# A change to a kernel

A Trainium2 kernel in raw Bass. Each change is traced through the code before it is run; then its result is given, and at the end why.

## The inputs

From the reference program:

~~~python
kernel_name = 'mk_gnn_preln_d1_gnn_r8_3e21d9'
~~~

The reference program's inputs, by name, type and shape:

~~~text
x: float32 [12500, 256]
src: int32 [212500]
dst: int32 [212500]
edge_attr_64: float32 [212500, 64]
edge_weight: float32 [212500]
L0_gnn_w1: float32 [64, 256]
L0_gnn_b1: float32 [256]
L0_gnn_w2: float32 [256, 256]
L0_gnn_b2: float32 [256]
L0_gnn_ln_w: float32 [256]
L0_gnn_ln_b: float32 [256]
L0_gnn_wq: float32 [256, 256]
L0_gnn_bq: float32 [256]
L0_gnn_wk: float32 [256, 256]
L0_gnn_bk: float32 [256]
L0_gnn_wv: float32 [256, 256]
L0_gnn_bv: float32 [256]
L0_gnn_wo: float32 [256, 256]
L0_gnn_bo: float32 [256]
L0_gnn_gate: float32 [1]
~~~

## The kernel

This version passes the check below. Parts that the changes do not touch are left out, as marked.

~~~python
from contextlib import ExitStack
import concourse.bass as bass
from concourse import mybir
F32 = mybir.dt.float32
BF16 = mybir.dt.bfloat16
I16 = mybir.dt.int16
I32 = mybir.dt.int32
ALU = mybir.AluOpType
ACT = mybir.ActivationFunctionType
AX_X = mybir.AxisListType.X
P = 128
N = 12500
E = 212500
H = 256
NH, HD = 8, 32
NRBF = 64
EPS = 1e-5
BUCKETS = -(-N // P)
NPAD = BUCKETS * P
LAST_ROWS = N - (BUCKETS - 1) * P
SHIFT = 7
COLS = E // P
TAIL = E - COLS * P
GC = 8
GROUPS = -(-(COLS + 1) // GC)
CPAD = GROUPS * GC
BODY = 16
BODIES = GROUPS // BODY
LASTG = GROUPS - 1
LASTC = COLS - LASTG * GC
RING = 4
NOBUCKET = 200
# ... lines 33 to 39 stand in the diff
TILE_SLOTS = (3, 4, 6, 7, 9, 10, 12, 13, 14)
UNIT = 2 * P
USHIFT = 8
DEPTH = 8
UNITS = -(-((E + BUCKETS * (UNIT - 1)) // UNIT) // DEPTH) * DEPTH
SLOTS = UNITS * UNIT
FULL = E // UNIT
REC = H + 4
R_CUT, R_DST, R_LOC = H, H + 1, H + 2
TAB = 3 * H
ZROWS = 16
ZPIECES = UNIT // ZROWS
KVDEPTH = 4
MDEPTH = 4
LAG = 3
QLAG = 2
NG = 7
NGROUPS = BUCKETS // NG
def build(nc, x, src, dst, rbf, weight, w1, b1, w2, b2, ln_w, ln_b, wq, bq, wk, bk, wv, bv, wo, bo, gate, out):
    recs = nc.dram_tensor("records", [SLOTS, REC], F32).ap()
    table = nc.dram_tensor("kvx_table", [NPAD, TAB], F32).ap()
    queries = nc.dram_tensor("query_table", [NPAD, H], F32).ap()
    base = nc.dram_tensor("x_plus_h", [NPAD, H], F32).ap()
    with ExitStack() as ctx:
        def sb(name, shape, dt, stack=ctx):
            return stack.enter_context(nc.sbuf_tensor(name, shape, dt))
        def sem(name):
            return ctx.enter_context(nc.semaphore(name))
        ident = sb("ident", [P, P], F32)
        ones_bf = sb("ones_bf", [P, P], BF16)
        iota1 = sb("iota1", [P, P], F32)
        wos = sb("wos", [P, 2, H], F32)
        bparts = sb("bparts", [3, 4 * H], BF16)
        unit_bucket = sb("unit_bucket", [1, UNITS + DEPTH], I32)
        lagged_bucket = sb("lagged_bucket", [1, UNITS + 2 * DEPTH], I32)
        BQ, BKV, BO = slice(0, H), slice(H, 3 * H), slice(3 * H, 4 * H)
        prep(nc, sem, x, src, dst, rbf, weight, w1, b1, w2, b2, ln_w, ln_b, wq, bq, wk, bk, wv, bv, wo, bo,
             gate, recs, table, queries, base, ident, ones_bf, iota1, wos, bparts, unit_bucket, lagged_bucket, BQ, BKV)
        aggr = sb("aggr", [P, BUCKETS + QLAG, H], F32)
        edges(nc, sem, recs, table, queries, ident, iota1, unit_bucket, lagged_bucket, aggr)
        finish(nc, sem, base, out, ident, ones_bf, wos, bparts, aggr, BO)
def prep(nc, sem, x, src, dst, rbf, weight, w1, b1, w2, b2, ln_w, ln_b, wq, bq, wk, bk, wv, bv, wo, bo,
         gate, recs, table, queries, base, ident, ones_bf, iota1, wos, bparts, unit_bucket, lagged_bucket, BQ, BKV):
    with ExitStack() as st:
        def sb(name, shape, dt=F32):
            return st.enter_context(nc.sbuf_tensor(name, shape, dt))
        def ps(name, shape, dt=F32):
            return st.enter_context(nc.psum_tensor(name, shape, dt))
        bucket = sb("bucket", [P, CPAD], BF16)
        meta = sb("meta", [P, CPAD, 4])
        pos = sb("pos", [P, CPAD])
        eq = sb("eq", [P, 7, TMAX], BF16)
        ids = sb("ids", [P, IDS])
        tri_f = sb("tri_f", [P, P])
        ones_f = sb("ones_f", [P, P])
        count = sb("count", [P, BUCKETS])
        cut = sb("cut", [P, BUCKETS + 1])
        above = sb("above", [P, BUCKETS + 1])
        run = sb("run", [P, IDS])
# ... lines 99 to 104 stand in the diff
        end_f = sb("end_f", [P, BUCKETS])
        end_col = sb("end_col", [BUCKETS, 1])
        w1d = sb("w1d", [P, H])
        b1t = sb("b1t", [P, 2])
        w2s = sb("w2s", [P, 2, H])
        b2b = sb("b2b", [P, H])
        wqs = sb("wqs", [P, 2, H])
        wkvs = sb("wkvs", [P, 2, 2 * H])
        lnw_b = sb("lnw_b", [P, H])
        lnb_b = sb("lnb_b", [P, H])
        gate_b = sb("gate_b", [P, 1])
        mhalf = sb("mhalf", [P, NB])
        rbf_in = sb("rbf_in", [P, RING, GC * NRBF])
        rT = sb("rT", [P, 2, 4 * P])
        hid = sb("hid", [P, 2, 2, 2, 4 * P])
        rows = sb("rows", [P, RING, GC, REC])
        slot_i = sb("slot_i", [P, RING, GC], I32)
        xg = sb("xg", [P, NB, H])
        hg = sb("hg", [P, NB, H])
        stats = sb("stats", [P, NB, 6])
        mv = sb("mv", [P, 2, NB, 2])
        ve = sb("ve", [P, 2, NB])
        r0 = sb("r0", [P, 2, NB])
        r2 = sb("r2", [P, 2, NB])
        rs = sb("rs", [P, 2, NB])
        nb = sb("nb", [P, 2, NB])
        kvx = sb("kvx", [P, NB, TAB])
        qf = sb("qf", [P, NB, H])
        xnT = sb("xnT", [P, 2, P])
        early = kvx[:].rearrange("p t f -> p (t f)")
        zero = early[:, 0:ZROWS * REC]
        unit_no = early[0:BUCKETS, ZROWS * REC:ZROWS * REC + UNITS]
        src_i = early[:, ZROWS * REC + UNITS:ZROWS * REC + UNITS + CPAD].bitcast(I32)
# ... lines 138 to 143 stand in the diff
        bias_r = rows[0:3, 3].rearrange("p c f -> p (c f)")[:, 4 * H:8 * H]
        bias_p = rows[0:3, 2].rearrange("p c f -> p (c f)")[:, 0:6 * H].bitcast(BF16).rearrange("p (k n) -> p k n", k=3)
        rT_ps = ps("rT_ps", [P, 4 * P])
        hid_ps = [ps(f"hid_ps{h}", [P, 4 * P]) for h in range(2)]
        w_ps = [ps(f"w_ps{k}", [P, 2, H]) for k in range(2)]
        tq_ps = ps("tq_ps", [P, 4 * P])
        kv_ps = ps("kv_ps", [P, 4 * P])
        cs_ps = ps("cs_ps", [P, TMAX])
        s = {n: sem("a_" + n) for n in (
            "filled", "consts", "src_loaded", "edges_loaded", "params_loaded", "x_loaded",
            "bucket_ready", "meta_ready", "tallied", "counted", "v", "totals", "ends_turned", "ends_ready", "unit_ready",
            "units_found", "zeros_stored", "tails_zeroed", "bias_done",
            "compared", "scanned", "scan_waited", "settled", "placed", "placed_waited", "tail_stored",
            "rbf_turned", "rT_out", "hid_done", "hid_out", "w_done", "w_out",
            "stats_done", "stats_waited", "aggregated", "ve_done", "pow_done", "small", "h_done", "base_done", "base_stored", "z_done",
            "lnw_done", "xn_done", "xnt_ps", "xnt_sb", "kv_done", "kv_out", "q_done", "q_out", "table_stored", "q_stored")}
        rbf_loaded = [sem(f"a_rbf_loaded{q}") for q in range(RING)]
        scattered = [sem(f"a_scattered{q}") for q in range(RING)]
        rbf_v = rbf[0:COLS * P, :].rearrange("(p t) f -> p t f", p=P)
        pieces = recs.rearrange("(n s) f -> n (s f)", s=ZROWS)
        NPAR = 16 * 17
        SEGMENTS = ((0, 1), (1, 2), (2, 3), (3, 7), (7, 9), (9, 10), (10, 11), (11, 12), (12, 13))
        def bodies(eng, body):
            for lo, hi in SEGMENTS:
                if hi - lo == 1:
                    body(lo, lo)
                else:
                    with eng.Fori(lo, hi) as i:
                        body(i, lo)
        def tiles_of(batch):
            return LASTB if batch == BATCHES - 1 else NB
        block = st.enter_context(nc.Block())
        @block.sync
        def _(sp):
            sp.wait_ge(s["filled"], 3)
            for to, of, loaded in ((src_i, src, "src_loaded"), (dst_i, dst, "edges_loaded"), (wgt, weight, "edges_loaded")):
                sp.dma_start(to[:, 0:COLS], of[0:COLS * P].rearrange("(p t) -> p t", p=P)).then_inc(s[loaded], 16)
                sp.dma_start(to[0:TAIL, COLS:COLS + 1], of[COLS * P:E].rearrange("(p t) -> p t", t=1)).then_inc(s[loaded], 16)
            for to, of in ((w1d[0:NRBF, :], w1), (w1d[NRBF:P, :], w1),
                           (w2s[:], w2.rearrange("(c p) n -> p c n", p=P)), (wos[:], wo.rearrange("(c p) n -> p c n", p=P)),
                           (wqs[:], wq.rearrange("(c p) n -> p c n", p=P)),
                           (wkvs[:, :, 0:H], wk.rearrange("(c p) n -> p c n", p=P)),
                           (wkvs[:, :, H:2 * H], wv.rearrange("(c p) n -> p c n", p=P)),
                           (lnw_b[:], ln_w.partition_broadcast(P)), (lnb_b[:], ln_b.partition_broadcast(P)),
                           (b2b[:], b2.partition_broadcast(P)), (gate_b[:], gate.partition_broadcast(P)),
                           (b1t[:, 0:1], b1[0:P].rearrange("(p a) -> p a", a=1)), (b1t[:, 1:2], b1[P:H].rearrange("(p a) -> p a", a=1)),
                           (bias_f[:, 0:H], bq.partition_broadcast(3)), (bias_f[:, H:2 * H], bk.partition_broadcast(3)),
                           (bias_f[:, 2 * H:3 * H], bv.partition_broadcast(3)), (bias_f[:, 3 * H:4 * H], bo.partition_broadcast(3))):
                sp.dma_start(to, of).then_inc(s["params_loaded"], 16)
            sp.wait_ge(s["consts"], 2)
            sp.dma_start(recs[FULL * UNIT:, :].rearrange("(u n s) f -> u n (s f)", n=ZPIECES, s=ZROWS),
                         zero[0:UNITS - FULL, :].unsqueeze(1).to_broadcast([UNITS - FULL, ZPIECES, ZROWS * REC])).then_inc(s["zeros_stored"], 16)
            def load(g, q, turned):
                if turned is not None:
                    sp.wait_ge(s["rbf_turned"], turned)
                of = rbf_v[:, g * GC:(g + 1) * GC, :] if isinstance(g, int) else rbf_v[:, bass.ds(g * GC, GC), :]
                sp.dma_start(rbf_in[:, q].rearrange("p (c f) -> p c f", c=GC), of).then_inc(rbf_loaded[q], 16)
            sp.wait_ge(s["filled"], 4)
            for q in range(RING):
                load(q, q, None)
            with sp.Fori(1, GROUPS // RING - 1) as i:
                for q in range(RING):
                    load(i * RING + q, q, i * RING + q - RING + 1)
            for q in range(RING - 1):
                load(LASTG - RING + 1 + q, q, LASTG - 2 * RING + 2 + q)
            sp.wait_ge(s["rbf_turned"], LASTG - RING + 1)
            last_in = rbf_in[:, RING - 1].rearrange("p (c f) -> p c f", c=GC)
            sp.dma_start(last_in[:, 0:LASTC, :], rbf_v[:, LASTG * GC:COLS, :]).then_inc(rbf_loaded[RING - 1], 16)
            sp.dma_start(last_in[0:TAIL, LASTC, :], rbf[COLS * P:E, :]).then_inc(rbf_loaded[RING - 1], 16)
        @block.gpsimd
        def _(pool):
            pool.memset(src_i[:, COLS:CPAD], NOBUCKET << SHIFT).then_inc(s["filled"], 1)
            pool.memset(dst_i[:, COLS:CPAD], 0).then_inc(s["filled"], 1)
            pool.memset(wgt[:, COLS:CPAD], 0.0).then_inc(s["filled"], 1)
            pool.memset(rbf_in[:, RING - 1, :], 0.0).then_inc(s["filled"], 1)
            pool.iota(ids[:, :], [[1, IDS]], base=0, channel_multiplier=0, allow_small_or_imprecise_dtypes=True).then_inc(s["consts"], 1)
            pool.memset(zero, 0.0).then_inc(s["consts"], 1)
            pool.memset(ident[:, :], 0.0).then_inc(s["consts"], 1)
            pool.memset(ones_bf[:, :], 1.0).then_inc(s["consts"], 1)
            pool.memset(ones_f[:, :], 1.0).then_inc(s["consts"], 1)
            pool.memset(zero98[:, :], 0.0).then_inc(s["consts"], 1)
            pool.memset(mhalf[:, :], -0.5).then_inc(s["consts"], 1)
            pool.iota(iota1[:, :], [[1, P]], base=1, channel_multiplier=0, allow_small_or_imprecise_dtypes=True).then_inc(s["consts"], 1)
            pool.iota(piece[:, :], [[1, ZPIECES]], base=0, channel_multiplier=0, allow_small_or_imprecise_dtypes=True).then_inc(s["consts"], 1)
            pool.iota(unit_no, [[1, UNITS]], base=0, channel_multiplier=0, allow_small_or_imprecise_dtypes=True).then_inc(s["consts"], 1)
            pool.wait_ge(s["consts"], 10)
            pool.affine_select(out=ident[:, :], in_=ident[:, :], compare_op=ALU.not_equal, fill=1.0, base=0,
                               pattern=[[-1, P]], channel_multiplier=1).then_inc(s["consts"], 1)
            pool.affine_select(out=tri_f[:, :], in_=ones_f[:, :], compare_op=ALU.is_gt, fill=0.0, base=0,
                               pattern=[[1, P]], channel_multiplier=-1).then_inc(s["consts"], 1)
            pool.memset(meta[:, :, 3], 0.0).then_inc(s["meta_ready"], 1)
            pool.wait_ge(s["edges_loaded"], 16 * 4)
            pool.tensor_copy(meta[:, :, 0], wgt).then_inc(s["meta_ready"], 1)
            pool.wait_ge(s["zeros_stored"], 16)
            pool.wait_ge(s["ends_ready"], 1)
            for c in range(ZPIECES):
                pool.indirect_dma_start(pieces, bass.IndirectOffsetOnAxis(ap=last_piece[:, c:c + 1], axis=0),
                                        zero[0:BUCKETS, :], None).then_inc(s["tails_zeroed"], 16)
            pool.wait_ge(s["tails_zeroed"], 16 * ZPIECES)
            def power(i, lo, h):
                n = tiles_of(lo)
                pool.wait_ge(s["ve_done"], i * 2 + h + 1)
                pool.tensor_tensor(r0[:, h, 0:n], ve[:, h, 0:n], mhalf[:, 0:n], ALU.pow).then_inc(s["pow_done"], 1)
            def scatter(g, k):
                q = k % RING
                pool.wait_ge(s["w_out"], g * 4 + 4)
                pool.wait_ge(s["placed"], g + 1)
                pool.sem_inc(s["placed_waited"], 1)
                tail = isinstance(g, int) and g == LASTG
                for t in range(LASTC if tail else GC):
                    pool.indirect_dma_start(recs, bass.IndirectOffsetOnAxis(ap=slot_i[:, q, t:t + 1], axis=0),
                                            rows[:, q, t, :], None).then_inc(scattered[q], 16)
                if tail:
                    pool.indirect_dma_start(recs, bass.IndirectOffsetOnAxis(ap=slot_i[0:TAIL, q, LASTC:LASTC + 1], axis=0),
                                            rows[0:TAIL, q, LASTC, :], None).then_inc(s["tail_stored"], 16)
            def body(i, lo):
                for k in range(BODY):
                    if lo < BATCHES and k in (2, 10):
                        power(i, lo, (2, 10).index(k))
                    scatter(i * BODY + k, k)
            bodies(pool, body)
            pool.wait_ge(s["tail_stored"], 16)
            for q in range(RING):
                pool.wait_ge(scattered[q], 16 * (GC * (GROUPS // RING) - (GC - LASTC) * (q == RING - 1)))
        @block.vector
        def _(dve):
            steps = [0]
            def link(ins):
                steps[0] += 1
                ins.then_inc(s["v"], 1)
                dve.wait_ge(s["v"], steps[0])
            dve.wait_ge(s["src_loaded"], 32)
            link(dve.tensor_scalar(bucket_i, src_i, SHIFT, None, ALU.logical_shift_right))
            dve.wait_ge(s["consts"], 12)
            dve.tensor_copy(bucket[:], bucket_i).then_inc(s["bucket_ready"], 1)
            dve.tensor_scalar(cut[:, 0:BUCKETS], ids[:, 0:BUCKETS], -1.0, 0.5, ALU.mult, ALU.add).then_inc(s["bucket_ready"], 1)
# ... lines 280 to 294 stand in the diff
            link(dve.tensor_copy(bias_p[:, 1, :], bias_r))
            link(dve.tensor_tensor(bias_p[:, 2, :], bias_r, bias_p[:, 1, :], ALU.subtract))
            link(dve.tensor_scalar(bias_f, bias_p[:, 0, :], ident[0:3, 0:1], None, ALU.mult))
            link(dve.scalar_tensor_tensor(bias_r, bias_p[:, 1, :], ident[0:3, 1:2], bias_f, ALU.mult, ALU.add))
            dve.scalar_tensor_tensor(bparts[:], bias_p[:, 2, :], ident[0:3, 2:3], bias_r, ALU.mult, ALU.add).then_inc(s["bias_done"], 1)
            dve.wait_ge(s["counted"], BUCKETS + 1 - VBUCKETS)
            link(dve.tensor_tensor(count[:, VBUCKETS:], above[:, VBUCKETS:BUCKETS], above[:, VBUCKETS + 1:], ALU.subtract))
            dve.tensor_scalar(count[:, VBUCKETS:], count[:, VBUCKETS:], 0.5, None, ALU.mult).then_inc(s["tallied"], 1)
            dve.wait_ge(s["totals"], 1)
            link(dve.tensor_scalar(units_i[:], kv_ps[:, 0:BUCKETS], 1.0, float(UNIT - 1), ALU.max, ALU.add))
            link(dve.tensor_scalar(units_i[:], units_i[:], USHIFT, None, ALU.logical_shift_right))
            link(dve.tensor_copy(units_f[:], units_i[:]))
            dve.tensor_tensor_scan(end_f[:], units_f[:], zero98[:], 0.0, ALU.add, ALU.add).then_inc(s["unit_ready"], 1)
            dve.wait_ge(s["unit_ready"], 1)
            link(dve.tensor_tensor(units_f[:], end_f[:], units_f[:], ALU.subtract))
            link(dve.scalar_tensor_tensor(run[:, 0:BUCKETS], units_f[:], float(UNIT), tq_ps[:, 0:BUCKETS], ALU.mult, ALU.add))
            dve.wait_ge(s["ends_turned"], 1)
            link(dve.tensor_copy(end_col[:], cs_ps[0:BUCKETS, 0:1]))
            link(dve.tensor_scalar(last_unit[:], end_col[:], float(ZPIECES), -float(ZPIECES), ALU.mult, ALU.add))
            link(dve.tensor_scalar(last_unit[:], last_unit[:], 0.0, None, ALU.max))
            dve.tensor_scalar(last_piece[:], piece[0:BUCKETS, :], last_unit[:, 0:1], None, ALU.add).then_inc(s["ends_ready"], 1)
            link(dve.tensor_scalar(src_i, src_i, P - 1, None, ALU.bitwise_and))
            dve.tensor_scalar(meta[:, :, 2], src_i, 1.0, 1.0, ALU.mult, ALU.add).then_inc(s["meta_ready"], 1)
            dve.wait_ge(s["edges_loaded"], 16 * 4)
            dve.tensor_scalar(meta[:, :, 1], dst_i, 1.0, 1.0, ALU.mult, ALU.add).then_inc(s["meta_ready"], 1)
            dve.tensor_scalar(unit_no, unit_no, end_col[:, 0:1], None, ALU.is_ge).then_inc(s["unit_ready"], 1)
            def compare(b, m, chunk, nth):
                lo, hi = CHUNKS[chunk]
                if m == 0 and not (isinstance(nth, int) and nth == 0):
                    dve.wait_ge(s["settled"], nth)
                c0, T = lo * BODY * GC, (hi - lo) * BODY * GC
                dve.tensor_scalar(eq[:, m, 0:T], bucket[:, c0:c0 + T], ids[:, bass.ds(b, 1)], None, ALU.is_equal).then_inc(s["compared"], 1)
            def count_up(b, m, chunk, nth):
                lo, hi = CHUNKS[chunk]
                T = (hi - lo) * BODY * GC
                dve.wait_ge(s["compared"], nth + 1)
                if not (isinstance(nth, int) and nth == 0):
                    dve.wait_ge(s["settled"], nth)
                dve.tensor_tensor_scan(cs_ps[:, 0:T], eq[:, m, 0:T], eq[:, m, 0:T], run[:, bass.ds(b, 1)], ALU.add, ALU.max).then_inc(s["scanned"], 1)
            def settle(b, m, chunk, nth):
                lo, hi = CHUNKS[chunk]
                c0, T = lo * BODY * GC, (hi - lo) * BODY * GC
                dve.wait_ge(s["scanned"], nth + 1)
                dve.sem_inc(s["scan_waited"], 1)
                dve.copy_predicated(pos[:, c0:c0 + T], eq[:, m, 0:T].bitcast(I16), cs_ps[:, 0:T])
                dve.tensor_copy(run[:, bass.ds(b, 1)], cs_ps[:, T - 1:T]).then_inc(s["settled"], 1)
            def first_chunk(j):
                for m in range(7):
                    compare(j * 7 + m, m, 0, j * 7 + m)
                for m in range(7):
                    count_up(j * 7 + m, m, 0, j * 7 + m)
                    settle(j * 7 + m, m, 0, j * 7 + m)
            first_chunk(0)
            with dve.Fori(1, BUCKETS // 7) as j:
                first_chunk(j)
            HU = UNITS // 2
            dve.wait_ge(s["units_found"], 1)
            for k, of in enumerate((kv_ps, tq_ps)):
                dve.tensor_scalar(unit_bucket[:, k * HU:(k + 1) * HU], of[0:1, 0:HU], float(BUCKETS - 1), None, ALU.min)
                dve.tensor_scalar(lagged_bucket[:, LAG + k * HU:LAG + (k + 1) * HU], of[0:1, 0:HU], float(BUCKETS - 1), None, ALU.min)
            dve.memset(lagged_bucket[:, 0:LAG], 0)
            dve.memset(unit_bucket[:, UNITS:], 0)
            dve.memset(lagged_bucket[:, LAG + UNITS:], 0).then_inc(s["unit_ready"], 1)
            dve.wait_ge(s["params_loaded"], NPAR)
            def statistics(of, i, lo, h, a, b):
                n = tiles_of(lo)
                for t in range(a, b):
                    dve.bn_stats(stats[:, t, :], of[:, t, :]).then_inc(s["stats_done"], 1)
                if b < n:
                    return
                before = i * (2 * NB) + h * n
                dve.wait_ge(s["stats_done"], before + n)
                dve.sem_inc(s["stats_waited"], 1)
                for t in range(n):
                    dve.bn_aggr(mv[:, h, t, :], stats[:, t, :]).then_inc(s["aggregated"], 1)
                dve.wait_ge(s["aggregated"], before + n)
                dve.tensor_scalar(ve[:, h, 0:n], mv[:, h, 0:n, 1], EPS, None, ALU.add).then_inc(s["ve_done"], 1)
            def normaliser(i, lo, h):
                n = tiles_of(lo)
                c = (i * 2 + h) * 5
                dve.wait_ge(s["pow_done"], i * 2 + h + 1)
                dve.tensor_tensor(r2[:, h, 0:n], r0[:, h, 0:n], r0[:, h, 0:n], ALU.mult).then_inc(s["small"], 1)
                dve.wait_ge(s["small"], c + 1)
                dve.tensor_tensor(r2[:, h, 0:n], r2[:, h, 0:n], ve[:, h, 0:n], ALU.mult).then_inc(s["small"], 1)
                dve.wait_ge(s["small"], c + 2)
                dve.tensor_scalar(r2[:, h, 0:n], r2[:, h, 0:n], -0.5, 1.5, ALU.mult, ALU.add).then_inc(s["small"], 1)
                dve.wait_ge(s["small"], c + 3)
                dve.tensor_tensor(rs[:, h, 0:n], r0[:, h, 0:n], r2[:, h, 0:n], ALU.mult).then_inc(s["small"], 1)
                dve.wait_ge(s["small"], c + 4)
                dve.scalar_tensor_tensor(nb[:, h, 0:n], mv[:, h, 0:n, 0], -1.0, rs[:, h, 0:n], ALU.mult, ALU.mult).then_inc(s["small"], 1)
            def prepare(i, lo, k):
                n = tiles_of(lo)
                if k == 0:
                    dve.wait_ge(s["x_loaded"], i * 16 + 16 if lo < BATCHES - 1 else i * 16 + 32)
                    statistics(xg, i, lo, 0, 0, 5)
                if k == 1:
                    statistics(xg, i, lo, 0, 5, n)
                if k == 6:
                    normaliser(i, lo, 0)
                if k == 8:
                    dve.wait_ge(s["h_done"], i * NB + n)
                    statistics(hg, i, lo, 1, 0, 5)
                if k == 9:
                    statistics(hg, i, lo, 1, 5, n)
                if k == 10:
                    dve.tensor_tensor(xg[:, 0:n], xg[:, 0:n], hg[:, 0:n], ALU.add).then_inc(s["base_done"], 1)
                if k == 14:
                    normaliser(i, lo, 1)
            def finish_xn(i, lo, k):
                n = tiles_of(lo - 1)
                if k == 0:
                    dve.wait_ge(s["z_done"], i * NB if lo < BATCHES else BUCKETS)
                    dve.tensor_tensor(hg[:, 0:n], hg[:, 0:n], lnw_b[:].unsqueeze(1).to_broadcast([P, n, H]), ALU.mult).then_inc(s["lnw_done"], 1)
                if k == 2:
                    dve.wait_ge(s["lnw_done"], i)
                    if lo > 1:
                        dve.wait_ge(s["table_stored"], i * 16 - 16)
                    dve.tensor_tensor(kvx[:, 0:n, 2 * H:3 * H], hg[:, 0:n], lnb_b[:].unsqueeze(1).to_broadcast([P, n, H]), ALU.add).then_inc(s["xn_done"], 1)
            def body(i, lo):
                chunk = next((c + 1 for c, (a, b) in enumerate(CHUNKS) if a <= lo < b), None)
                begun, ended = CHUNKS[chunk - 1]
                each = -(-BUCKETS // (ended - begun))
                done = (BUCKETS, 2 * BUCKETS, 3 * BUCKETS, 3 * BUCKETS + 100, 3 * BUCKETS + 200)[chunk - 1]
                done, own = done + (i - begun) * each, (i - begun) * each
                for k in range(BODY):
                    g = i * BODY + k
                    mine = range(each * k // BODY, each * (k + 1) // BODY) if chunk < len(CHUNKS) else range(0)
                    if 1 <= lo <= BATCHES:
                        finish_xn(i, lo, k)
                    for m, b in enumerate(mine):
                        compare(own + b, m, chunk, done + b)
                    for j in range(4):
                        q = k % RING
                        if j == 0 and not (lo == 0 and k < RING):
                            dve.wait_ge(scattered[q], (i * (BODY // RING) + k // RING) * (16 * GC))
                        dve.wait_ge(s["w_done"], g * 4 + j + 1)
                        dve.tensor_tensor(rows[:, q, 2 * j:2 * j + 2, 0:H], w_ps[j % 2][:], b2b[:].unsqueeze(1).to_broadcast([P, 2, H]), ALU.add).then_inc(s["w_out"], 1)
                        if 1 <= j <= len(mine):
                            settle(own + mine[j - 1], j - 1, chunk, done + mine[j - 1])
                        if j < len(mine):
                            count_up(own + mine[j], j, chunk, done + mine[j])
                    for m in range(3, len(mine)):
                        if m > 3:
                            count_up(own + mine[m], m, chunk, done + mine[m])
                        settle(own + mine[m], m, chunk, done + mine[m])
                    if lo < BATCHES:
                        prepare(i, lo, k)
# ... lines 442 to 448 stand in the diff
            pe.wait_ge(s["unit_ready"], 1)
            pe.transpose(cs_ps[0:BUCKETS, 0:P], end_f[:], ident[:]).then_inc(s["ends_turned"], 1)
            HU = UNITS // 2
            pe.wait_ge(s["unit_ready"], 2)
            for k, to in enumerate((kv_ps, tq_ps)):
                m = pe.matmul(to[0:1, 0:HU], ones_f[0:BUCKETS, 0:1], unit_no[:, k * HU:(k + 1) * HU], start=True, stop=True)
            m.then_inc(s["units_found"], 1)
            pe.wait_ge(s["params_loaded"], NPAR)
            def turn(g, k, i, final):
                pe.wait_ge(rbf_loaded[k % RING], 16 * (GROUPS // RING + 1) if final else (i * (BODY // RING) + k // RING) * 16 + 16)
                if not (isinstance(g, int) and g == 0):
                    pe.wait_ge(s["rT_out"], g)
                for c in range(4):
                    m = pe.transpose(rT_ps[:, c * P:(c + 1) * P], rbf_in[:, k % RING, c * P:(c + 1) * P], ident[:])
                m.then_inc(s["rbf_turned"], 1)
            def hidden(g, k, c):
                if c == 0:
                    pe.wait_ge(s["rT_out"], g + 1)
                if not (isinstance(g, int) and g == 0 and c == 0):
                    pe.wait_ge(s["hid_out"], g * 2 + c)
                for h in range(2):
                    half = slice(h * NRBF, (h + 1) * NRBF)
                    m = pe.matmul(hid_ps[h][:], w1d[half, c * P:(c + 1) * P], rT[half, k % 2, :], start=True, stop=True)
                m.then_inc(s["hid_done"], 1)
            def filters(g, k, j):
                if j == 0:
                    pe.wait_ge(s["hid_out"], g * 2 + 2)
                if not (isinstance(g, int) and g == 0 and j < 2):
                    pe.wait_ge(s["w_out"], g * 4 + j - 1)
                for h in range(2):
                    for c in range(2):
                        m = pe.matmul(w_ps[j % 2][:, h, :], hid[:, k % 2, c, h, j * P:(j + 1) * P], w2s[:, c, :],
                                      start=(h == 0 and c == 0), stop=(c == 1), skip_group_check=True)
                m.then_inc(s["w_done"], 1)
            def node_turn(i, lo, t):
                c = (i - 1) * NB + t
                if t == 0:
                    pe.wait_ge(s["bias_done"], 1)
                    pe.wait_ge(s["xn_done"], i)
                if not (lo == 1 and t == 0):
                    pe.wait_ge(s["q_out"], c)
                else:
                    pe.wait_ge(s["unit_ready"], 3)
                for k in range(2):
                    m = pe.transpose(tq_ps[:, k * P:(k + 1) * P], kvx[:, t, 2 * H + k * P:2 * H + (k + 1) * P], ident[:])
                m.then_inc(s["xnt_ps"], 1)
            def node_tables(i, lo, t):
                c = (i - 1) * NB + t
                pe.wait_ge(s["xnt_sb"], c + 1)
                if not (lo == 1 and t == 0):
                    pe.wait_ge(s["kv_out"], c)
                pe.matmul(kv_ps[:, 0:2 * H], ones_bf[0:3, :], bparts[:, BKV], start=True, stop=False)
                for k in range(2):
                    m = pe.matmul(kv_ps[:, 0:2 * H], xnT[:, k, :], wkvs[:, k, :], start=False, stop=(k == 1))
                m.then_inc(s["kv_done"], 1)
                pe.matmul(tq_ps[:, H:2 * H], ones_bf[0:3, :], bparts[:, BQ], start=True, stop=False)
                for k in range(2):
                    m = pe.matmul(tq_ps[:, H:2 * H], xnT[:, k, :], wqs[:, k, :], start=False, stop=(k == 1))
                m.then_inc(s["q_done"], 1)
            turn(0, 0, 0, False)
            turn(1, 1, 0, False)
            hidden(0, 0, 0)
            hidden(0, 0, 1)
            def body(i, lo):
                end = lo == BODIES - 1
                for k in range(BODY):
                    g = i * BODY + k
                    t = TILE_SLOTS.index(k) if 1 <= lo <= BATCHES and k in TILE_SLOTS[:tiles_of(lo - 1)] else None
                    more, more2 = not (end and k + 1 >= BODY), not (end and k + 2 >= BODY)
                    if more:
                        hidden(g + 1, k + 1, 0)
                    filters(g, k, 0)
                    filters(g, k, 1)
                    if more:
                        hidden(g + 1, k + 1, 1)
                    if more2:
                        turn(g + 2, k + 2, i, end and k + 2 == BODY - 1)
                    if t is not None:
                        node_turn(i, lo, t)
                    filters(g, k, 2)
# ... lines 529 to 533 left out
        def _(act):
            def load_x(batch, lo):
                n = tiles_of(lo)
                if lo < BATCHES - 1:
                    rows_x = x[batch * NB * P:(batch + 1) * NB * P, :] if isinstance(batch, int) else x[bass.ds(batch * (NB * P), NB * P), :]
# ... lines 539 to 546 left out
            def tally(b, q, n):
                if n is not None:
                    act.wait_ge(s["counted"], n)
                act.activation(tallied[:, q * CPAD:(q + 1) * CPAD], bucket[:], ACT.Sign, bias=cut[:, bass.ds(b, 1)],
                               accum_out=above[:, bass.ds(b, 1)]).then_inc(s["counted"], 1)
            for n in range(3):
                tally(VBUCKETS + n, n % 2, n - 1 if n >= 2 else None)
            with act.Fori(1, (BUCKETS - VBUCKETS) // 2) as i:
                for q in range(2):
                    tally(i * 2 + VBUCKETS + 1 + q, 1 - q, i * 2 + q)
            act.wait_ge(s["counted"], BUCKETS + 1 - VBUCKETS)
# ... lines 558 to 572 left out
            def place(g, k, i, lo):
# ... lines 574 to 576 left out
                act.activation(rows[:, q, :, H:REC], meta[:, bass.ds(g * GC, GC), :], ACT.Copy)
                act.activation(slot_i[:, q, :], pos[:, bass.ds(g * GC, GC)], ACT.Copy, bias=-1.0).then_inc(s["placed"], 1)
            def prepare(i, lo, k):
# ... lines 580 to 587 left out
                if k == 11:
                    act.wait_ge(s["base_done"], i + 1)
                    to = base[bass.ds(i * (NB * P), n * P), :].rearrange("(t p) f -> p t f", p=P)
# ... lines 591 to 608 left out
            def store(i, lo):
                n = tiles_of(lo - 1)
                c = i * NB if lo < BATCHES else BUCKETS
                to = bass.ds((i - 1) * (NB * P), n * P)
# ... lines 613 to 649 left out
def edges(nc, sem, recs, table, queries, ident, iota1, unit_bucket, lagged_bucket, aggr):
    with ExitStack() as st:
        def sb(name, shape, dt=F32):
            return st.enter_context(nc.sbuf_tensor(name, shape, dt))
# ... lines 654 to 656 left out
        dst_i = sb("udst", [P, DEPTH, 2], I32)
# ... lines 658 to 685 left out
        def turns(eng, body):
            for k in range(DEPTH):
                body(k, k, 0, True, False)
            with eng.Fori(1, TURNS - 1) as i:
# ... lines 690 to 701 left out
        def _(sp):
            sp.dma_start(aggr[:, QLAG:QLAG + DEPTH, :], q_v[:, 0:DEPTH, :]).then_inc(q_in[0], 16)
            def unit(u, k, i, first, last):
# ... lines 705 to 708 left out
                sp.dma_start(rec[:, k], rec_v[u] if isinstance(u, int) else rec_v[bass.ds(u, 1)].rearrange("a p j f -> p (a j) f")).then_inc(rec_in[k], 16)
# ... lines 710 to 713 left out
        def _(pool):
            def gather(u, k, i, first):
# ... lines 716 to 719 left out
                for j in range(2):
                    pool.indirect_dma_start(kvx[:, k, j, :], None, table,
                                            bass.IndirectOffsetOnAxis(ap=dst_i[:, k, j:j + 1], axis=0),
# ... lines 723 to 731 left out
        def _(act):
# ... lines 733 to 748 left out
            def exponent(u, k, i, first):
# ... lines 750 to 753 left out
                for j in range(2):
                    m = act.activation(ex[:, q, j, :], sc[:, q, j, :], ACT.Exp, bias=mx[:, q, j:j + 1], accum_out=sm[:, q, j:j + 1])
                m.then_inc(s["exp_ready"], 1)
            def keep(u, k, b):
# ... lines 758 to 761 left out
                act.activation(aggr[:, bass.ds(b + 1, 1), :].rearrange("p a f -> p (a f)"), zrow[:], ACT.Copy)
                act.wait_ge(s["ag_done"], u + 1)
                act.activation(aggr[:, bass.ds(b, 1), :].rearrange("p a f -> p (a f)"), ag_ps[k % 2][:, 0:H], ACT.Copy).then_inc(s["ag_added"], 1)
# ... lines 765 to 770 left out
            def unit(u, k, i, first, last):
                if k == 0:
                    _, bucket_of[:] = nc.values_load_multi_w_load_instructions(
                        lagged_bucket[0:1, 0:DEPTH] if first else lagged_bucket[0:1, bass.ds(u, DEPTH)],
                        engines=[mybir.EngineType.Activation], min_val=0, max_val=BUCKETS - 1,
                        skip_runtime_bounds_check_because="the table was clamped to the last bucket where it was written")
# ... lines 777 to 783 left out
            _, rest = nc.values_load_multi_w_load_instructions(lagged_bucket[0:1, UNITS:UNITS + DEPTH], engines=[mybir.EngineType.Activation], min_val=0, max_val=BUCKETS - 1,
                        skip_runtime_bounds_check_because="the table was clamped to the last bucket where it was written")
# ... lines 786 to 788 left out
        def _(pe):
# ... lines 790 to 796 left out
            def query(u, k, b, first):
# ... lines 798 to 802 left out
                for j in range(2):
                    m = pe.matmul(q_ps[k % 2][:, j, :], ohT[:, k % 2, j, :], aggr[:, bass.ds(b + QLAG, 1), :].rearrange("p a f -> p (a f)"), start=(j == 0), stop=True, skip_group_check=True)
                m.then_inc(s["qe_done"], 1)
            def aggregate(u, k, b, begin):
# ... lines 807 to 819 left out
                pe.matmul(ag_ps[k % 2][:, 0:H], ident[:], aggr[:, bass.ds(b, 1), :].rearrange("p a f -> p (a f)"), start=False, stop=True).then_inc(s["ag_done"], 1)
# ... lines 821 to 824 left out
            def unit(u, k, i, first, last):
                ahead(turn, TURN_AHEAD, u, k, i, first, last)
                if k == 0:
                    _, near[:] = nc.values_load_multi_w_load_instructions(
                        lagged_bucket[0:1, 0:DEPTH + LAG + 1] if first else lagged_bucket[0:1, bass.ds(u, DEPTH + LAG + 1)],
                        engines=[mybir.EngineType.PE], min_val=0, max_val=BUCKETS - 1,
                        skip_runtime_bounds_check_because="the table was clamped to the last bucket where it was written")
# ... lines 832 to 836 left out
            _, rest = nc.values_load_multi_w_load_instructions(lagged_bucket[0:1, UNITS:UNITS + DEPTH], engines=[mybir.EngineType.PE], min_val=0, max_val=BUCKETS - 1,
                        skip_runtime_bounds_check_because="the table was clamped to the last bucket where it was written")
# ... lines 839 to 841 left out
        def _(dve):
            dve.memset(zrow[:], 0.0)
            dve.memset(aggr[:, 0:QLAG, :], 0.0).then_inc(s["zeroed"], 1)
            def select(u, k, i, first):
# ... lines 846 to 849 left out
                for j in range(2):
                    m = dve.tensor_scalar(ohb[:, k, j, :], iota_bf[:], rec[:, k, j, R_LOC:R_LOC + 1], None, ALU.is_equal)
                m.then_inc(s["onehot_ready"], 1)
            def query_key(u, k, i, first):
# ... lines 854 to 856 left out
                dve.tensor_tensor(kvx[:, k, :, 0:H], q_ps[q][:], kvx[:, k, :, 0:H], ALU.mult).then_inc(s["qk_done"], 1)
            def physical(u, k, i, first):
                dve.tensor_tensor(kvx[:, k, :, 2 * H:3 * H], rec[:, k, :, 0:H], kvx[:, k, :, 2 * H:3 * H], ALU.mult).then_inc(s["phys_done"], 1)
            def score(u, k, i, first):
# ... lines 861 to 864 left out
                dve.tensor_reduce(sc[:, q], kvx[:, k, :, 0:H].rearrange("p j (h d) -> p j h d", h=NH), AX_X, ALU.add).then_inc(s["scored"], 1)
            def weigh(u, k, i, first):
                q = k % 2
                dve.wait_ge(s["scored"], u + 1)
                dve.scalar_tensor_tensor(sc[:, q], sc[:, q], float(HD) ** -0.5, rec[:, k, :, R_CUT:R_CUT + 1].to_broadcast([P, 2, NH]), ALU.mult, ALU.mult).then_inc(s["weighted"], 1)
# ... lines 870 to 877 left out
            def normalise(u, k, i, first):
# ... lines 879 to 882 left out
                dve.tensor_tensor(attn_ps[q][:, 0:2 * NH].rearrange("p (j h) -> p j h", j=2), ex[:, q],
                                  rc[:, q].unsqueeze(2).to_broadcast([P, 2, NH]), ALU.mult).then_inc(s["attn_ready"], 1)
            def attend(u, k, i, first):
                q = k % 2
                dve.wait_ge(s["attn_ready"], u + 1)
                dve.tensor_tensor(kvx[:, k, :, H:2 * H].rearrange("p j (h d) -> p j h d", h=NH),
                                  kvx[:, k, :, H:2 * H].rearrange("p j (h d) -> p j h d", h=NH),
                                  attn_ps[q][:, 0:2 * NH].rearrange("p (j h) -> p j h", j=2).unsqueeze(3).to_broadcast([P, 2, NH, HD]), ALU.mult).then_inc(s["av_done"], 1)
# ... lines 891 to 911 left out
def finish(nc, sem, base, out, ident, ones_bf, wos, bparts, aggr, BO):
    with ExitStack() as st:
        def sb(name, shape, dt=F32):
            return st.enter_context(nc.sbuf_tensor(name, shape, dt))
# ... lines 916 to 930 left out
        def pairs(eng, body):
            for q in range(2):
                body(q, q, 0, True, False)
            with eng.Fori(1, PAIRS - 1) as i:
# ... lines 935 to 939 left out
        def _(sp):
            def store(g, q):
                sp.wait_ge(s["summed"], g * NG + NG)
                to = out_v[g] if isinstance(g, int) else out_v[bass.ds(g, 1)].rearrange("a p t f -> p (a t) f")
                sp.dma_start(to, ot[:, q]).then_inc(stored[q], 16)
            def group(g, q, i, first, last):
                if not first:
                    store(g - 2, q)
                of = base_v[g] if isinstance(g, int) else base_v[bass.ds(g, 1)].rearrange("a p t f -> p (a t) f")
# ... lines 949 to 996 left out
        def _(dve):
            def copy(g, q, first):
                if not first:
                    dve.wait_ge(s["turned"], g * NG - NG)
                of = aggr[:, g * NG:(g + 1) * NG, :] if isinstance(g, int) else aggr[:, bass.ds(g * NG, NG), :]
                dve.tensor_copy(ag[:, q], of).then_inc(s["copied"], 1)
            def group(g, q, i, first, last):
# ... lines 1004 to 1010 left out
                for t in range(NG):
                    b = (q * NG + t) % 2
                    dve.wait_ge(s["projected"], g * NG + t + 1)
                    dve.tensor_tensor(ot[:, q, t, :], o_ps[b][:, 0:H], bs[:, q, t, :], ALU.add).then_inc(s["summed"], 1)
# ... lines 1015 to 1033 left out
~~~

## The check

Each version is built for the chip and then run in the instruction-level simulator with its race detector on. The run must end, and the outputs must be finite and agree with the reference within bounds. A version can fail by a data race, a semaphore race, a deadlock, NaN or inf, wrong values, a read of memory that it has not written, or a refusal by the build. The simulator fills memory that was never written with NaN and refuses most reads of bytes that still belong to an earlier tile. The race detector takes semaphore waits and drains, with what follows from them, as order. Queue order serves between TensorE's matmuls and transposes, except in the row-tile case below; on another engine it does not order a compute instruction's write after an earlier compute instruction's read, whatever the distance. It also counts as data races, when nothing orders them, two engines on one PSUM bank and 32-partition quadrant, reads included; two matmuls from different row tiles of one tiling mode into one bank and quadrant; and two Pool instructions in which different Q7 cores both read or both write the same 16 partitions, the cores being counted from each operand's start partition. A wait on an engine's compute instruction covers its earlier compute instructions. Most reads of SBUF or PSUM bytes last written under another tensor's name are refused, padding included.

## Change 1, to the kernel above

~~~diff
--- before.py
+++ after.py
@@ -33,7 +33,9 @@
 CHUNKS = ((0, 1), (1, 3), (3, 7), (7, 11), (11, 13))
 TMAX = 512
 IDS = BUCKETS + 2
-VBUCKETS = 46
+VBUCKETS = 62
+PAIR_SHIFT = 12
+PAIR = 1 << PAIR_SHIFT
 NB = 9
 BATCHES = -(-BUCKETS // NB)
 LASTB = BUCKETS - (BATCHES - 1) * NB
@@ -99,6 +101,9 @@
         piece = sb("piece", [P, ZPIECES])
         last_unit = sb("last_unit", [BUCKETS, 1])
         last_piece = sb("last_piece", [BUCKETS, ZPIECES], I32)
+        both = sb("both", [P, VBUCKETS // 2])
+        both_i = sb("both_i", [P, VBUCKETS // 2], I32)
+        odd_i = sb("odd_i", [P, VBUCKETS // 2], I32)
         zero98 = sb("zero98", [P, BUCKETS])
         units_i = sb("units_i", [P, BUCKETS], I32)
         units_f = sb("units_f", [P, BUCKETS])
@@ -138,6 +143,9 @@
         dst_i = qf[:].rearrange("p t f -> p (t f)")[:, 0:CPAD].bitcast(I32)
         wgt = hg[:].rearrange("p t f -> p (t f)")[:, 0:CPAD]
         bucket_i = pos[:].bitcast(I32)
+        pair_i = rows[:, 0].rearrange("p c f -> p (c f)")[:, 0:CPAD].bitcast(I32)
+        pair = rows[:, 1].rearrange("p c f -> p (c f)")[:, 0:CPAD // 2].bitcast(BF16)
+        worth = rows[:, 1].rearrange("p c f -> p (c f)")[:, CPAD // 2:CPAD].bitcast(BF16)
         tallied = hid[:].rearrange("p a b c e -> p (a b c e)")
         equal = eq[:].rearrange("p a t -> p (a t)")
         bias_f = rows[0:3, 3].rearrange("p c f -> p (c f)")[:, 0:4 * H]
@@ -280,15 +288,28 @@
             dve.memset(cut[:, BUCKETS:], 0.5 - BUCKETS).then_inc(s["bucket_ready"], 1)
             dve.memset(run[:], 0.0).then_inc(s["bucket_ready"], 1)
             dve.wait_ge(s["bucket_ready"], 4)
-            def tally(b, q):
-                dve.tensor_scalar(equal[:, q * CPAD:(q + 1) * CPAD], bucket[:], ids[:, bass.ds(b, 1)], 0.0, ALU.is_equal, ALU.add,
-                                  accum_out=count[:, bass.ds(b, 1)]).then_inc(s["tallied"], 1)
+            link(dve.tensor_scalar(pair_i, src_i, SHIFT + 1, None, ALU.logical_shift_right))
+            link(dve.tensor_copy(pair, pair_i))
+            link(dve.tensor_scalar(pair_i, bucket_i, 1, None, ALU.bitwise_and))
+            link(dve.tensor_scalar(worth, pair_i, float(PAIR - 1), 1.0, ALU.mult, ALU.add))
+            def tally(m, q):
+                dve.scalar_tensor_tensor(equal[:, q * CPAD:(q + 1) * CPAD], pair, ids[:, bass.ds(m, 1)], worth, ALU.is_equal, ALU.mult,
+                                         accum_out=both[:, bass.ds(m, 1)]).then_inc(s["tallied"], 1)
             tally(0, 0)
             tally(1, 1)
-            with dve.Fori(1, VBUCKETS // 2) as i:
+            dve.wait_ge(s["tallied"], 1)
+            tally(2, 0)
+            with dve.Fori(1, VBUCKETS // 4) as i:
                 for q in range(2):
-                    dve.wait_ge(s["tallied"], i * 2 + q - 1)
-                    tally(i * 2 + q, q)
+                    dve.wait_ge(s["tallied"], i * 2 + q)
+                    tally(i * 2 + q + 1, 1 - q)
+            dve.wait_ge(s["tallied"], VBUCKETS // 2)
+            link(dve.tensor_copy(both_i[:], both[:]))
+            link(dve.tensor_scalar(odd_i[:], both_i[:], PAIR_SHIFT, None, ALU.logical_shift_right))
+            link(dve.tensor_scalar(both_i[:], both_i[:], PAIR - 1, None, ALU.bitwise_and))
+            halves = count[:, 0:VBUCKETS].rearrange("p (m a) -> p m a", a=2)
+            link(dve.tensor_copy(halves[:, :, 0], both_i[:]))
+            link(dve.tensor_copy(halves[:, :, 1], odd_i[:]))
             dve.wait_ge(s["params_loaded"], NPAR)
             link(dve.tensor_copy(bias_p[:, 0, :], bias_f))
             link(dve.tensor_tensor(bias_r, bias_f, bias_p[:, 0, :], ALU.subtract))
@@ -442,7 +463,7 @@
             bodies(dve, body)
         @block.tensor
         def _(pe):
-            pe.wait_ge(s["tallied"], VBUCKETS + 1)
+            pe.wait_ge(s["tallied"], VBUCKETS // 2 + 1)
             pe.wait_ge(s["consts"], 12)
             pe.matmul(kv_ps[:, 0:BUCKETS], ones_f[:], count[:], start=True, stop=True)
             pe.matmul(tq_ps[:, 0:BUCKETS], tri_f[:], count[:], start=True, stop=True).then_inc(s["totals"], 1)
~~~

### Trace

1. Hunks, in order.
 - Hunk 1: VBUCKETS goes from 46 to 62; PAIR_SHIFT = 12 and PAIR = 4096 are new.
 - Hunk 2: new SBUF tensors `both` (F32), `both_i` and `odd_i` (I32), each [128, 31].
 - Hunk 3: new views `pair_i` (rows slot 0, words 0:1664), `pair` (slot 1, words 0:832 as bf16) and `worth` (slot 1, words 832:1664 as bf16).
 - Hunk 4: the DVE tally now counts two buckets per pass, through `scalar_tensor_tensor` with `accum_out` into `both`, then unpacks into `count[:, 0:62]`. It touches `v`, `tallied` and `eq`.
 - Hunk 5: PE waits for `tallied` >= VBUCKETS // 2 + 1 = 32.

2. Constants. BUCKETS = 98, COLS = 1660, TAIL = 20, GROUPS = 208, CPAD = 1664, UNITS = 928. Is 62 consistent on the ScalarE side? `for n in range(3)` gives buckets 62, 63, 64. `act.Fori(1, (98 - 62) // 2)` runs i = 1..17, giving 65 (i=1, q=0, buffer 1, wait `counted` 2) up to 34+62+1+1 = 98 (wait 35). The total is 3 + 34 = 37, and both waits use BUCKETS + 1 - VBUCKETS = 37. `cut` and `above` have 99 columns, so index 98 fits. `count[:, 62:]` has 36 columns; `above[:, 62:98]` and `above[:, 63:99]` also have 36. The split agrees.

3. Space. The outer tensors take 12896 bytes per partition. The prep tensors before the change sum to about 179944 (rows 33280, kvx 27648, meta 26624, hid 16384 and the rest). With 372 new bytes the total is near 193.2 KB against about 208 KiB usable, a margin of almost 20 KB. PSUM is unchanged.

4. View bounds. One rows slot is 8 * 260 = 2080 words, so 1664 fits. `pair` is 832 words = 1664 bf16; `worth` starts at word 832, 4-byte aligned, and ends at 1664. The two are disjoint. The bias views occupy slots 2 and 3 only. All new names are views of `rows`, or tensors written before their first read. `eq` has 3584 elements and two slots need 3328.

5. Source data. `src_i` is words 5088:6752 of `kvx`, clear of `zero` and `unit_no`. It is filled by the Pool memset, then DMAs issued after `sp.wait_ge(s["filled"], 3)`; DVE has `dve.wait_ge(s["src_loaded"], 32)`. The new read `src_i >> 8` comes before `link(dve.tensor_scalar(src_i, src_i, P - 1, ...bitwise_and))`, and its own link wait orders the later overwrite. `bucket_i` aliases `pos`; its first later write is `copy_predicated` in `settle`, after the linked new read.

6. Preparation. Bucket 200 (padding, 25600 >> 7) gives pair 100; real pairs reach 48. All are exact in bf16. `pair_i` is rewritten by `bucket_i & 1` only after the linked copy into `pair` has finished. `worth` is 0*4095+1 = 1 or 4095+1 = 4096, both exact in bf16. Int32 input with arithmetic and a float output is the form of the `meta` line; shifts and masks stay int32 to int32.

7. Tally loop. m=0 uses slot 0 and m=1 slot 1. `wait_ge(tallied, 1)` precedes m=2, slot 0: tally 0 has finished. `Fori(1, 15)`: i=1, q=0 waits 2 and runs m=3 in slot 1 (tally 1 done); i=1, q=1 waits 3 and runs m=4 in slot 0 (tally 2 done). In the middle, i=7, q=0 waits 14 for m=15, slot 1, last used by m=13, the 14th. At the end, i=14, q=1 waits 29 for m=30, slot 0, last used by m=28, the 29th. That is 31 tallies over columns 0..30, so every `both` column is written and no slot is overwritten early.

8. Is the sum exact? Per partition the value is even + 4096*odd with even + odd <= 1664, so at most 6815744 < 2^24. The low field never reaches 4096. The VectorE computes in fp32 and integers below 2^24 stay exact, as the Trainium skill's VectorE page states. The elementwise bf16 output holds 0, 1 or 4096 and the accumulator target is F32. What operation folds the accumulator of `scalar_tensor_tensor`? The old `tensor_scalar` named add as its second op; here the second op is mult. If the fold followed op1, the product would be zero and the counts wrong. The Trainium skill does not say which, and the printed passing code has no such call on VectorE. An additive accumulator is the natural meaning, but this stays an open risk.

9. Operand legality. `pair` and `worth` are both SBUF and start at partition 0, as does `ids`, so the mixed-quadrant rule is not met. The scalar is an F32 [P, 1] column, ready under `wait_ge(s["consts"], 12)`.

10. Unpacking. `wait_ge(tallied, 31)` covers all accumulator outputs before `both_i` is copied. Each following step is linked: `odd_i = both_i >> 12` is complete before `both_i` is masked in place. `halves[:, :, 0]` is column 2m and receives the even count; `[:, :, 1]` is 2m+1 and receives the odd one. Bit 0 of the bucket selected worth 4096, so the assignment matches, and all 62 columns are written.

11. PE. The later `tensor_scalar` on `count[:, 62:]` adds the 32nd increment. It issues after the linked unpack, so `pe.wait_ge(s["tallied"], 32)` covers both parts of `count`. DVE alone increments `tallied`, so no wait can be met by a different order.

12. Later users of rows slots 0 and 1. DVE writes columns 0:H in the main body, past the wait for 31 tallies. ScalarE `place` writes columns H:REC, which overlap the old `pair` and `worth` bytes. Its opening lines 574 to 576 are left out; it reads `pos`, which `settle` fills, after all tallies on DVE. Any wait making that read valid covers the tallies too. The pool scatter reads rows only after `w_out` and `placed`. `eq` is next written by `compare`, likewise after the wait for 31. The left-out ScalarE lines could hold a wait on `tallied` or `v`; nothing printed shows one.

13. Weighing. Counts, indices, exactness and orders close. The riskiest new access is the reuse of rows slots 0 and 1, closed by `dve.wait_ge(s["tallied"], VBUCKETS // 2)` ahead of everything that leads to `settled`. What remains is the accumulation rule of `scalar_tensor_tensor`, which would give wrong values if it followed op1. The forecast is that the version passes.

Verdict before the run: it passes the check (chance of passing: 86 in 100).

### Result

The version passed the check. It also gave the right result on a Trainium2 chip.

## Why change 1 passed

A near version failed with a data race:

~~~text
RaceCondition: Single-core race (core 0)
WRITE(rows) without proper synchronization with prior op WRITE(rows) that updates a_params_loaded to 224, but this WRITE only waited on a_params_loaded >= 0. The prior op is SDMA packets on HWDGE queue of SP (qSPDynamicHW) engines 0,1,2 (#19 on engine 0).
Prior Instruction I-72 :  SP DMACopy out=[dt.float32@rows_set+6240:[[8320, 3], [1, 256]]] in=[dt.float32@in_L0_gnn_bq_set:[[0, 3], [1, 256]]] queue=qSPDynamicHW mode=Copy oob_is_err=True cce_op=AluOpType.bypass single_packet=False ant_dge_precooked=True  update:S[a_params_loaded]+=16
[cut]
~~~

From that version to this one:

~~~diff
--- before.py
+++ after.py
@@ -144,7 +144,7 @@
         wgt = hg[:].rearrange("p t f -> p (t f)")[:, 0:CPAD]
         bucket_i = pos[:].bitcast(I32)
-        pair_i = rows[:, 2].rearrange("p c f -> p (c f)")[:, 0:CPAD].bitcast(I32)
-        pair = rows[:, 3].rearrange("p c f -> p (c f)")[:, 0:CPAD // 2].bitcast(BF16)
-        worth = rows[:, 3].rearrange("p c f -> p (c f)")[:, CPAD // 2:CPAD].bitcast(BF16)
+        pair_i = rows[:, 0].rearrange("p c f -> p (c f)")[:, 0:CPAD].bitcast(I32)
+        pair = rows[:, 1].rearrange("p c f -> p (c f)")[:, 0:CPAD // 2].bitcast(BF16)
+        worth = rows[:, 1].rearrange("p c f -> p (c f)")[:, CPAD // 2:CPAD].bitcast(BF16)
         tallied = hid[:].rearrange("p a b c e -> p (a b c e)")
         equal = eq[:].rearrange("p a t -> p (a t)")
@@ -297,8 +297,10 @@
                                          accum_out=both[:, bass.ds(m, 1)]).then_inc(s["tallied"], 1)
             tally(0, 0)
-            with dve.Fori(0, VBUCKETS // 4) as i:
+            tally(1, 1)
+            dve.wait_ge(s["tallied"], 1)
+            tally(2, 0)
+            with dve.Fori(1, VBUCKETS // 4) as i:
                 for q in range(2):
-                    if q:
-                        dve.wait_ge(s["tallied"], i * 2 + q)
+                    dve.wait_ge(s["tallied"], i * 2 + q)
                     tally(i * 2 + q + 1, 1 - q)
             dve.wait_ge(s["tallied"], VBUCKETS // 2)
~~~

The easiest place to break is the scratch memory for `pair_i`, `pair` and `worth`. They borrow `rows` while SP's parameter DMAs are in flight, and DVE reaches `dve.wait_ge(s["params_loaded"], NPAR)` only after the tallies. `bias_f`, the target of four of those DMAs, is words 0:1024 of slot 3, partitions 0 to 2. `bias_p` takes slot 2. The lines `pair_i = rows[:, 0]...` and `pair = rows[:, 1]...` keep the scratch off both. The printed writers of slots 0 and 1 come later, in the main bodies.

The near version had `pair` in slot 3, words 0:832, and `worth` at 832:1664. The message names the `bq` DMA into `rows_set+6240`. A slot is 8 * 260 = 2080 words, so 6240 is the start of slot 3. That DMA is the 14th parameter load, hence 16 * 14 = 224. A later WRITE of `rows` had waited for `a_params_loaded >= 0`. The message does not print that write; it is likely `link(dve.tensor_copy(pair, pair_i))`, the first DVE write there.

The deciding rule comes from the code and the message: a write over the target of one of SP's DMAs needs a wait that shows that DMA complete. The Trainium skill's DMA page agrees that only the full completion count shows that the data has landed.

The trace in hindsight. The forecast was right. Step 4 decided it with "The bias views occupy slots 2 and 3 only", though it did not name the DMAs in flight or the late `params_loaded` wait. Step 13 closed the reuse of slots 0 and 1 by the `tallied` wait; that covers later users only, and the earlier side rests on step 4. Recounted: 37 `counted` increments, 31 tallies, 193212 bytes, and a largest sum of 4096 * 1664 = 6815744, below 2^24. The result settles step 8's doubt: the accumulator of `scalar_tensor_tensor` adds here, in the simulator and on the chip. Step 12 leaned on left-out ScalarE lines; the pass shows no race there in the simulator.

To carry over. When scratch views are placed in a borrowed buffer, list every DMA already issued into its slots, and check that the scratch is disjoint from each target or written after a wait on that DMA's full count.
